# A whole macaron block in raw Bass: MoE FFN, causal 16-head attention, MoE FFN, with per-engine streams and hand-counted semaphores

A Trainium2 kernel in raw Bass, reviewed for correctness before it was run.

## The reference

~~~python
import numpy as np
import jax
import jax.numpy as jnp
def _softmax(x, axis=-1):
    return jax.nn.softmax(x, axis=axis)
def _gelu(x):
    return jax.nn.gelu(x, approximate=True)
def _silu(x):
    return jax.nn.silu(x)
def _sigmoid(x):
    return jax.nn.sigmoid(x)
def _layernorm(x, axis=-1, eps=1e-05):
    m = jnp.mean(x, axis=axis, keepdims=True)
    v = jnp.var(x, axis=axis, keepdims=True)
    return (x - m) / jnp.sqrt(v + eps)
def _scatter_add(tgt, idx, src, axis=0):
    return tgt.at[idx].add(src)
def _segment_sum(src, seg, n):
    return jax.ops.segment_sum(src, seg, n)
kernel_name = 'mk_macaron_d1_jaxref_r8_874586'
def setup_inputs(seed: int=0):
    np.random.seed(seed)
    _w = jnp.asarray
    def _L0_attn_setup():
        import jax, jax.numpy as jnp
        import numpy as np
        B, T, C = (64, 32, 128)
        N_HEAD, HEAD_SIZE, KV_RANK = (16, 64, 128)
        BLOCK_SIZE = 32
        key = jax.random.key(seed)
        ks = jax.random.split(key, 5)
        HD = N_HEAD * HEAD_SIZE
        def init(k, shape):
            fan_in = shape[0]
            bound = 1.0 / np.sqrt(fan_in)
            return jax.random.uniform(k, shape, jnp.float32, -bound, bound)
        return {'x': jax.random.normal(ks[0], (B, T, C), jnp.float32), 'w_kv_down': init(ks[1], (C, KV_RANK)), 'w_kv_up': init(ks[2], (KV_RANK, 2 * HD)), 'w_q': init(ks[3], (C, HD)), 'w_out': init(ks[4], (HD, C))}
    _L0_attn_in = _L0_attn_setup()
    def _L0_ffn_setup():
        import jax, jax.numpy as jnp
        import numpy as np
        D_MODEL = 128
        HIDDEN = 512
        NUM_EXPERTS = 8
        TOP_K = 2
        NUM_SHARED = 2
        def _gelu(x):
            return jax.nn.gelu(x, approximate=False)
        key = jax.random.key(seed)
        ks = jax.random.split(key, 12)
        s = 0.02
        return {'x': jax.random.normal(ks[0], (2, 256, D_MODEL), dtype=jnp.float32), 'rW': jax.random.normal(ks[1], (D_MODEL, NUM_EXPERTS), dtype=jnp.float32) * s, 'rb': jnp.zeros((NUM_EXPERTS,), dtype=jnp.float32), 'W1': jax.random.normal(ks[2], (NUM_EXPERTS, D_MODEL, HIDDEN), dtype=jnp.float32) * s, 'b1': jnp.zeros((NUM_EXPERTS, HIDDEN), dtype=jnp.float32), 'W2': jax.random.normal(ks[3], (NUM_EXPERTS, HIDDEN, D_MODEL), dtype=jnp.float32) * s, 'b2': jnp.zeros((NUM_EXPERTS, D_MODEL), dtype=jnp.float32), 'sW1': jax.random.normal(ks[4], (NUM_SHARED, D_MODEL, HIDDEN), dtype=jnp.float32) * s, 'sb1': jnp.zeros((NUM_SHARED, HIDDEN), dtype=jnp.float32), 'sW2': jax.random.normal(ks[5], (NUM_SHARED, HIDDEN, D_MODEL), dtype=jnp.float32) * s, 'sb2': jnp.zeros((NUM_SHARED, D_MODEL), dtype=jnp.float32)}
    _L0_ffn_in = _L0_ffn_setup()
    _d = {'L0_attn_x': _L0_attn_in['x'], 'L0_attn_w_kv_down': _L0_attn_in['w_kv_down'], 'L0_attn_w_kv_up': _L0_attn_in['w_kv_up'], 'L0_attn_w_q': _L0_attn_in['w_q'], 'L0_attn_w_out': _L0_attn_in['w_out'], 'L0_ffn_rW': _L0_ffn_in['rW'], 'L0_ffn_rb': _L0_ffn_in['rb'], 'L0_ffn_W1': _L0_ffn_in['W1'], 'L0_ffn_b1': _L0_ffn_in['b1'], 'L0_ffn_W2': _L0_ffn_in['W2'], 'L0_ffn_b2': _L0_ffn_in['b2'], 'L0_ffn_sW1': _L0_ffn_in['sW1'], 'L0_ffn_sb1': _L0_ffn_in['sb1'], 'L0_ffn_sW2': _L0_ffn_in['sW2'], 'L0_ffn_sb2': _L0_ffn_in['sb2']}
    _x0 = _d['L0_attn_x']
    _d['L0_attn_x'] = jax.random.normal(jax.random.fold_in(jax.random.key(seed), 1), (1, 2048, 128), dtype=_x0.dtype)
    del _x0
    return _d
def reference(L0_attn_x, L0_attn_w_kv_down, L0_attn_w_kv_up, L0_attn_w_q, L0_attn_w_out, L0_ffn_rW, L0_ffn_rb, L0_ffn_W1, L0_ffn_b1, L0_ffn_W2, L0_ffn_b2, L0_ffn_sW1, L0_ffn_sb1, L0_ffn_sW2, L0_ffn_sb2):
    def _L0_attn_ref(x, w_kv_down, w_kv_up, w_q, w_out):
        import jax, jax.numpy as jnp
        import numpy as np
        B, T, C = (64, 32, 128)
        N_HEAD, HEAD_SIZE, KV_RANK = (16, 64, 128)
        BLOCK_SIZE = 32
        Bx, Tx, Cx = x.shape
        HD = N_HEAD * HEAD_SIZE
        latent_kv = x @ w_kv_down
        kv = latent_kv @ w_kv_up
        k, v = (kv[..., :HD], kv[..., HD:])
        k = k.reshape(Bx, Tx, N_HEAD, HEAD_SIZE)
        v = v.reshape(Bx, Tx, N_HEAD, HEAD_SIZE)
        q = (x @ w_q).reshape(Bx, Tx, N_HEAD, HEAD_SIZE)
        scale = HEAD_SIZE ** (-0.5)
        att = jnp.einsum('bqhd,bkhd->bhqk', q, k) * scale
        causal = jnp.tril(jnp.ones((Tx, Tx), dtype=bool))
        att = jnp.where(causal, att, -jnp.inf)
        att = jax.nn.softmax(att, axis=-1)
        y = jnp.einsum('bhqk,bkhd->bqhd', att, v)
        y = y.reshape(Bx, Tx, HD)
        return y @ w_out
    def _L0_ffn_ref(x, rW, rb, W1, b1, W2, b2, sW1, sb1, sW2, sb2):
        import jax, jax.numpy as jnp
        import numpy as np
        D_MODEL = 128
        HIDDEN = 512
        NUM_EXPERTS = 8
        TOP_K = 2
        NUM_SHARED = 2
        def _gelu(x):
            return jax.nn.gelu(x, approximate=False)
        B, L, D = x.shape
        xf = x.reshape(-1, D)
        sh = _gelu(jnp.einsum('td,sdh->sth', xf, sW1) + sb1[:, None, :])
        shared = jnp.einsum('sth,shd->std', sh, sW2) + sb2[:, None, :]
        shared = shared.mean(axis=0)
        gates = xf @ rW + rb
        topk_vals, topk_idx = jax.lax.top_k(gates, TOP_K)
        topk_probs = jax.nn.softmax(topk_vals, axis=-1)
        onehot = topk_idx[:, :, None] == jnp.arange(NUM_EXPERTS)[None, None, :]
        w = jnp.sum(topk_probs[:, :, None] * onehot, axis=1)
        h = _gelu(jnp.einsum('td,edh->eth', xf, W1) + b1[:, None, :])
        y = jnp.einsum('eth,ehd->etd', h, W2) + b2[:, None, :]
        moe = jnp.einsum('te,etd->td', w, y)
        return (shared + moe).reshape(B, L, D)
    x = L0_attn_x
    x = x + 0.5 * _L0_ffn_ref(_layernorm(x, axis=-1), L0_ffn_rW, L0_ffn_rb, L0_ffn_W1, L0_ffn_b1, L0_ffn_W2, L0_ffn_b2, L0_ffn_sW1, L0_ffn_sb1, L0_ffn_sW2, L0_ffn_sb2)
    x = x + _L0_attn_ref(_layernorm(x, axis=-1), L0_attn_w_kv_down, L0_attn_w_kv_up, L0_attn_w_q, L0_attn_w_out)
    x = x + 0.5 * _L0_ffn_ref(_layernorm(x, axis=-1), L0_ffn_rW, L0_ffn_rb, L0_ffn_W1, L0_ffn_b1, L0_ffn_W2, L0_ffn_b2, L0_ffn_sW1, L0_ffn_sb1, L0_ffn_sW2, L0_ffn_sb2)
    return x
_drawn_inputs = setup_inputs
def setup_inputs(seed=0):
    import zlib
    import numpy as np
    out = dict(_drawn_inputs(seed))
    spreads = {'L0_ffn_rb': (0.0, 0.1),
     'L0_ffn_b1': (0.0, 0.465),
     'L0_ffn_b2': (0.0, 0.1),
     'L0_ffn_sb1': (0.0, 0.472),
     'L0_ffn_sb2': (0.0, 0.1)}
    factors = {'L0_attn_w_kv_down': 3.661,
     'L0_attn_w_kv_up': 3.688,
     'L0_attn_w_q': 8.0,
     'L0_attn_w_out': 3.715}
    for name, (base, spread) in spreads.items():
        noise = np.random.default_rng([zlib.crc32(name.encode()), seed]).standard_normal(out[name].shape)
        drawn = base * np.exp(spread * noise) if base else spread * noise
        out[name] = jnp.asarray(drawn.astype(out[name].dtype))
    for name, factor in factors.items():
        out[name] = (out[name] * factor).astype(out[name].dtype)
    return out
~~~

## The kernel

A first version; none has passed the check yet.

The kernel keeps the residual in SBUF and runs LayerNorm, the top-2-of-8 MoE with two shared experts, causal attention and the MoE again, with every engine's stream written by hand. First-layer FFN products and attention scores use float32r high/low splits to reach near-fp32 accuracy. The approximate row maximum is subtracted inside the score matmul through two extra contraction rows. Heads go in pairs A/B, so the next head's projections, splits and maxima overlap the current head's scores and weighting.

~~~python
from contextlib import ExitStack
import numpy as np
import concourse.bass as bass
from concourse import mybir
F32 = mybir.dt.float32
F32R = mybir.dt.float32r
BF16 = mybir.dt.bfloat16
ALU = mybir.AluOpType
ACT = mybir.ActivationFunctionType
AX = mybir.AxisListType
P = 128
BANK = 512
NEG = -1.0e30
BIG = 3.0e38
EPS = 1e-5
GQ = BANK // P
def head_steps(tiles):
    return [(g, j) for g in range(tiles // GQ) for j in range(GQ * g + GQ)]
def max_chunks(tiles):
    return [(i, c) for i in range(tiles) for c in range(i // GQ + 1)]
def macaron_kernel(nc, x, w_kv_down, w_kv_up, w_q, w_out, rW, rb, W1, b1, W2, b2, sW1, sb1, sW2, sb2, out):
    T, C = x.shape[1], x.shape[2]
    TILES = T // P
    GROUPS = T // BANK
    HD = w_q.shape[1]
    DH = 64
    PAIRS = HD // (2 * DH)
    E, _, HID = W1.shape
    S = sW1.shape[0]
    ALL = E + S
    HT = HID // P
    SCALE = float(DH) ** -0.5
    STEPS = head_steps(TILES)
    NS = len(STEPS)
    CHUNKS = max_chunks(TILES)
    NC = len(CHUNKS)
    MU = NC + 1
    assert C == P and TILES % GQ == 0 and NS % 4 == 0 and TILES * E == P
    UNIT_END = {STEPS.index((g, GQ * g + GQ - 1)): g for g in range(GROUPS)}
    CHUNK_FROM = {"A": 6, "B": 12}
    MAX_SLOT = {k: v + NC // 2 + 1 for k, v in CHUNK_FROM.items()}
    ROW_SLOT = {k: v + 1 for k, v in MAX_SLOT.items()}
    OUT_T = {13: 0, 15: 1, 27: 2}
    NORM_LAG = 2
    with ExitStack() as ctx:
        def sb(name, shape, dt=F32):
            return ctx.enter_context(nc.sbuf_tensor(name, shape, dt))
        def sem(name):
            return ctx.enter_context(nc.semaphore(name))
        bank = [ctx.enter_context(nc.psum_tensor(f"bank{i}", [P, BANK], F32)) for i in range(8)]
        resid = sb("resid", [P, TILES, P])
        xn = sb("xn", [P, TILES, P])
        latT = xn[:].rearrange("p a c -> p (a c)")
        xnT = sb("xnT", [P, T])
        xnT_hi = sb("xnT_hi", [P, T], F32R)
        xnT_lo = sb("xnT_lo", [P, T], F32R)
        qk_stage = sb("qk_stage", [P, 2, T])
        ypair = sb("ypair", [P, TILES, P])
        w1_hi = sb("w1_hi", [P, ALL, HID], F32R)
        w1_lo = sb("w1_lo", [P, ALL, HID], F32R)
        w2 = sb("w2", [P, ALL, HT, P])
        b1T = sb("b1T", [P, ALL, HT])
        b2_sb = sb("b2_sb", [E, P])
        sb2_all = sb("sb2_all", [P, S, P])
        rw_sb = sb("rw_sb", [P, E])
        rb_all = sb("rb_all", [P, E])
        hbuf = sb("hbuf", [P, 2 * HT, BANK])
        b1_rows = hbuf[0:ALL * HT, 2 * HT - 1, 0:P]
        stat = sb("stat", [P, 6, TILES])
        gate = sb("gate", [P, 8, TILES, E])
        rev = sb("rev", [P, E])
        wT = latT[0:E, :]
        minus_half = sb("minus_half", [P, TILES])
        ident = sb("ident", [P, P])
        ident_b = sb("ident_b", [P, P], BF16)
        mask_qk = sb("mask_qk", [P, P], BF16)
        mask_kq = sb("mask_kq", [P, P], BF16)
        wdown = sb("wdown", [P, P])
        wpair = sb("wpair", [P, 3, P])
        wo_pair = sb("wo_pair", [P, P])
        q_both = {"A": xnT_hi, "B": sb("q_both_B", [P, T], F32R)}
        q_hi_m = {h: sb(f"q_hi_m_{h}", [DH + 2, T], F32R) for h in "AB"}
        k_hi2 = {"A": xnT_lo, "B": sb("k_hi2_B", [P, T], F32R)}
        k_lo_1 = {h: sb(f"k_lo_1_{h}", [DH + 2, T], F32R) for h in "AB"}
        v_one = {h: sb(f"v_one_{h}", [P, TILES, DH + 1]) for h in "AB"}
        v_stage = hbuf[:, 5:7, :].rearrange("p a (b d) -> p (a b) d", d=DH)
        prob = hbuf[:, 0:4, :]
        yT = hbuf[:, 4, :]
        max_part = sb("max_part", [P, TILES, GROUPS])
        max_q = sb("max_q", [P, TILES])
        max_hi = sb("max_hi", [TILES, P], F32R)
        max_lo = sb("max_lo", [TILES, P], F32R)
        recip = sb("recip", [P, 2, GQ])
        HALF = {"A": (0, DH), "B": (DH, P)}
        OTHER = {"A": (DH, P), "B": (0, DH)}
        def w1_raw(e):
            if e < 2 * T // HID:
                return qk_stage[:].rearrange("p a t -> p (a t)")[:, e * HID:(e + 1) * HID]
            e -= 2 * T // HID
            return ypair[:].rearrange("p a t -> p (a t)")[:, e * HID:(e + 1) * HID]
        def max_bank(h, use):
            return bank[4 + ("AB".index(h) * MU + use) % 2]
        x_loaded, small_loaded, out_stored = sem("x_loaded"), sem("small_loaded"), sem("out_stored")
        w1_loaded = sem("w1_loaded")
        w2_loaded = sem("w2_loaded")
        pool_passed = sem("pool_passed")
        pool_step, consts_ready = sem("pool_step"), sem("consts_ready")
        dve_step = sem("dve_step")
        var_ready, rstd_ready, xn_ready = sem("var_ready"), sem("rstd_ready"), sem("xn_ready")
        xnT_mm, xnT_copied, xnT_split = sem("xnT_mm"), sem("xnT_copied"), sem("xnT_split")
        w1_hi_ready, w1_lo_ready = sem("w1_hi_ready"), sem("w1_lo_ready")
        gate_mm, gap_ready, gap_exp = sem("gate_mm"), sem("gap_ready"), sem("gap_exp")
        gate_ready, wT_mm, wT_copied, bias_mm = sem("gate_ready"), sem("wT_mm"), sem("wT_copied"), sem("bias_mm")
        b1_mm, b1T_ready = sem("b1_mm"), sem("b1T_ready")
        bias_read, rows_split, recip_done = (
            sem("bias_read"), sem("rows_split"), sem("recip_done"))
        h_mm, gelu_done, y_mm, y_added = sem("h_mm"), sem("gelu_done"), sem("y_mm"), sem("y_added")
        lat_mm, lat_copied = sem("lat_mm"), sem("lat_copied")
        wpair_loaded, wo_loaded = sem("wpair_loaded"), sem("wo_loaded")
        proj_mm, staged = sem("proj_mm"), sem("staged")
        hi_ready, v_ready, lo_ready, dup_loaded = sem("hi_ready"), sem("v_ready"), sem("lo_ready"), sem("dup_loaded")
        mx_mm, mx_read, max_ready = sem("mx_mm"), sem("mx_read"), sem("max_ready")
        rows_ready, rows_loaded = sem("rows_ready"), sem("rows_loaded")
        st_mm, exp_done, pv_mm, normed = sem("st_mm"), sem("exp_done"), sem("pv_mm"), sem("normed")
        yT_mm, yT_copied, op_mm, op_added = sem("yT_mm"), sem("yT_copied"), sem("op_mm"), sem("op_added")
        CR_GELU, CR_Y, CR_YA = HT, 2, 2
        CR_ST, CR_PV, CR_O, CR_MX, CR_OP = 2, 4, 2, 2, 1
        resid_flat = resid[:].rearrange("p a c -> p (a c)")
        x_tok = x.rearrange("o (a p) c -> p (o a) c", p=P)
        out_tok = out.rearrange("o (a p) c -> p (o a) c", p=P)
        block = ctx.enter_context(nc.Block())
        @block.sync
        def _(sp):
            sp.dma_start(resid[:], x_tok).then_inc(x_loaded, 16)
            sp.dma_start(rw_sb[:], rW).then_inc(small_loaded, 16)
            sp.dma_start(rb_all[:], rb.rearrange("(a e) -> a e", a=1).broadcast_to([P, E])).then_inc(small_loaded, 16)
            sp.dma_start(b1_rows[0:E * HT, :], b1.rearrange("e (h p) -> (e h) p", p=P)).then_inc(small_loaded, 16)
            sp.dma_start(b1_rows[E * HT:ALL * HT, :], sb1.rearrange("e (h p) -> (e h) p", p=P)).then_inc(small_loaded, 16)
            for e in range(ALL):
                src = W1[e] if e < E else sW1[e - E]
                sp.dma_start(w1_raw(e), src).then_inc(w1_loaded, 16)
            for s in range(S):
                sp.dma_start(sb2_all[:, s, :], sb2[s:s + 1, :].broadcast_to([P, P])).then_inc(small_loaded, 16)
            sp.dma_start(b2_sb[:], b2).then_inc(small_loaded, 16)
            sp.dma_start(wdown[:], w_kv_down).then_inc(small_loaded, 16)
            for e in range(ALL):
                src = W2[e] if e < E else sW2[e - E]
                sp.dma_start(w2[:, e, :, :], src.rearrange("(h p) d -> p h d", p=P)).then_inc(w2_loaded, 16)
            def load_wpair(pair):
                at = pair * P
                sp.dma_start(wpair[:, 0, :], w_q[:, bass.ds(at, P)]).then_inc(wpair_loaded, 16)
                sp.dma_start(wpair[:, 1, :], w_kv_up[:, bass.ds(at, P)]).then_inc(wpair_loaded, 16)
                sp.dma_start(wpair[:, 2, :], w_kv_up[:, bass.ds(at + HD, P)]).then_inc(wpair_loaded, 16)
            def duplicate(h, n):
                lo, hi = HALF[h]
                o_lo, o_hi = OTHER[h]
                sp.wait_ge(hi_ready, 2 * n + 1)
                sp.dma_start(k_hi2[h][o_lo:o_hi, :].bitcast(F32), k_hi2[h][lo:hi, :].bitcast(F32)).then_inc(dup_loaded, 16)
                sp.wait_ge(hi_ready, 2 * n + 2)
                sp.dma_start(q_hi_m[h][0:DH, :].bitcast(F32), q_both[h][lo:hi, :].bitcast(F32)).then_inc(dup_loaded, 16)
            def max_rows(h, n):
                sp.wait_ge(rows_ready, n + 1)
                sp.dma_start(q_hi_m[h][DH:DH + 1, :].bitcast(F32), max_hi[:].bitcast(F32)).then_inc(rows_loaded, 16)
                sp.dma_start(q_hi_m[h][DH + 1:DH + 2, :].bitcast(F32), max_lo[:].bitcast(F32)).then_inc(rows_loaded, 16)
            load_wpair(0)
            duplicate("A", 0)
            max_rows("A", 0)
            def pair_body(p, last=False):
                sp.wait_ge(op_added, GROUPS * p + CR_OP)
                sp.dma_start(wo_pair[:], w_out[bass.ds(p * P, P), :]).then_inc(wo_loaded, 16)
                if not last:
                    sp.wait_ge(proj_mm, 12 * p + 12)
                    load_wpair(p + 1)
                duplicate("B", 2 * p + 1)
                max_rows("B", 2 * p + 1)
                if not last:
                    duplicate("A", 2 * p + 2)
                    max_rows("A", 2 * p + 2)
            with sp.Fori(0, PAIRS - 1) as p:
                pair_body(p)
            pair_body(PAIRS - 1, last=True)
            sp.wait_ge(y_added, CR_YA + 2 * GROUPS * ALL)
            sp.dma_start(out_tok, resid[:]).then_inc(out_stored, 16)
            sp.wait_ge(out_stored, 16)
        @block.gpsimd
        def _(pool):
            pool.memset(ident[:], 0.0).then_inc(pool_step, 1)
            pool.memset(mask_qk[:], 0.0).then_inc(pool_step, 1)
            pool.memset(mask_kq[:], 0.0).then_inc(pool_step, 1)
            pool.memset(minus_half[:], -0.5).then_inc(pool_step, 1)
            pool.wait_ge(pool_step, 4)
            pool.affine_select(out=ident[:], in_=ident[:], compare_op=ALU.not_equal, fill=1.0, base=0,
                               pattern=[[-1, P]], channel_multiplier=1).then_inc(pool_step, 1)
            pool.affine_select(out=mask_qk[:], in_=mask_qk[:], compare_op=ALU.is_ge, fill=NEG, base=0,
                               pattern=[[-1, P]], channel_multiplier=1).then_inc(pool_step, 1)
            pool.affine_select(out=mask_kq[:], in_=mask_kq[:], compare_op=ALU.is_ge, fill=NEG, base=0,
                               pattern=[[1, P]], channel_multiplier=-1).then_inc(pool_step, 1)
            pool.wait_ge(pool_step, 7)
            for h in "AB":
                pool.memset(k_lo_1[h][DH:DH + 2, :].bitcast(F32), -1.0).then_inc(pool_step, 1)
                pool.wait_ge(pool_step, 8 + 2 * "AB".index(h))
                pool.memset(v_one[h][:, :, DH:DH + 1], 1.0).then_inc(pool_step, 1)
                pool.wait_ge(pool_step, 9 + 2 * "AB".index(h))
            for e in range(E):
                pool.memset(rev[:, e:e + 1], float(E - e)).then_inc(pool_step, 1)
            pool.wait_ge(pool_step, 11 + E)
            pool.tensor_copy(ident_b[:], ident[:]).then_inc(consts_ready, 1)
            def rstd(norm):
                pool.wait_ge(var_ready, norm + 1)
                pool.tensor_tensor(stat[:, 4, :], stat[:, 3, :], minus_half[:], ALU.pow).then_inc(rstd_ready, 1)
            def split_hi(h, n, pair):
                lo, hi = HALF[h]
                pool.wait_ge(staged, 12 * pair + 8)
                pool.sem_inc(pool_passed, 1)
                pool.tensor_copy(k_hi2[h][lo:hi, :], qk_stage[lo:hi, 1, :]).then_inc(hi_ready, 1)
                pool.wait_ge(hi_ready, 2 * n + 1)
                pool.sem_inc(pool_passed, 1)
                pool.tensor_copy(q_both[h][lo:hi, :], qk_stage[lo:hi, 0, :]).then_inc(hi_ready, 1)
                pool.wait_ge(hi_ready, 2 * n + 2)
                pool.sem_inc(pool_passed, 1)
            rstd(0)
            rstd(1)
            split_hi("A", 0, 0)
            def pair_body(p, last=False):
                pool.wait_ge(st_mm, 2 * NS * p + 1)
                split_hi("B", 2 * p + 1, p)
                pool.wait_ge(pv_mm, 2 * NS * p + CR_PV)
                pool.wait_ge(staged, 12 * p + 12)
                pool.sem_inc(pool_passed, 1)
                pool.tensor_copy(v_one["B"][:, :, 0:DH], v_stage[:]).then_inc(v_ready, 1)
                pool.wait_ge(v_ready, p + 1)
                pool.sem_inc(pool_passed, 1)
                if not last:
                    pool.wait_ge(st_mm, 2 * NS * p + NS)
                    split_hi("A", 2 * p + 2, p + 1)
            with pool.Fori(0, PAIRS - 1) as p:
                pair_body(p)
            pair_body(PAIRS - 1, last=True)
            rstd(2)
        @block.scalar
        def _(act):
            act.sem_inc(gelu_done, CR_GELU)
            act.sem_inc(exp_done, CR_ST)
            def copy_xnT(norm):
                for g in range(GROUPS):
                    act.wait_ge(xnT_mm, GROUPS * norm + g + 1)
                    act.activation(xnT[:, g * BANK:(g + 1) * BANK], bank[g][:], ACT.Copy).then_inc(xnT_copied, 1)
            def ffn(f):
                copy_xnT(2 * f)
                if f == 0:
                    for e in range(ALL):
                        act.wait_ge(w1_loaded, 16 * ALL)
                        act.activation(w1_hi[:, e, :], w1_raw(e), ACT.Copy).then_inc(w1_hi_ready, 1)
                act.wait_ge(gap_ready, f + 1)
                act.activation(gate[:, 7, :, 0], stat[:, 0, :], ACT.Exp).then_inc(gap_exp, 1)
                for g in range(GROUPS):
                    act.wait_ge(wT_mm, GROUPS * f + g + 1)
                    act.activation(wT[:, g * BANK:(g + 1) * BANK], bank[g][0:E, :], ACT.Copy).then_inc(wT_copied, 1)
                act.wait_ge(b1T_ready, 1)
                with act.Fori(0, GROUPS) as g:
                    for e in range(ALL):
                        y_at = (f * GROUPS + g) * ALL + e
                        act.wait_ge(y_mm, y_at - 2 + 1 + CR_Y)
                        for ht in range(HT):
                            act.wait_ge(h_mm, y_at * HT + ht + 1)
                            act.activation(hbuf[:, e % 2 * HT + ht, :], bank[ht][:], ACT.Gelu,
                                           bias=b1T[:, e, ht:ht + 1]).then_inc(gelu_done, 1)
            ffn(0)
            copy_xnT(1)
            for g in range(GROUPS):
                act.wait_ge(lat_mm, g + 1)
                act.activation(latT[:, g * BANK:(g + 1) * BANK], bank[4 + g][:], ACT.Copy).then_inc(lat_copied, 1)
            def stage(pair, k):
                act.wait_ge(proj_mm, 12 * pair + k + 1)
                src = bank[6 + k % 2]
                if k < 8:
                    act.activation(qk_stage[:, k // 4, k % 4 * BANK:(k % 4 + 1) * BANK], src[:], ACT.Copy)\
                       .then_inc(staged, 1)
                else:
                    tiles = slice(GQ * (k - 8), GQ * (k - 8) + GQ)
                    v = src[:].rearrange("p (a d) -> p a d", a=GQ)
                    act.activation(v_one["A"][:, tiles, 0:DH], v[:, :, 0:DH], ACT.Copy)
                    act.activation(v_stage[:, tiles, :], v[:, :, DH:P], ACT.Copy).then_inc(staged, 1)
            for k in range(12):
                stage(0, k)
            def copy_yT(p, g):
                act.wait_ge(yT_mm, GROUPS * p + g + 1)
                act.activation(yT, bank[6][:], ACT.Copy).then_inc(yT_copied, 1)
            def pair_body(p, last=False):
                for n in range(2 * NS):
                    s = n % NS
                    g, j = STEPS[s]
                    at = max(GQ * g, j)
                    width = (GQ * g + GQ - at) * P
                    act.wait_ge(st_mm, 2 * NS * p + n + 1)
                    act.wait_ge(pv_mm, 2 * NS * p + n + 1)
                    act.activation(prob[:, n % 4, 0:width], bank[n % 2][:, 0:width], ACT.Exp, scale=SCALE)\
                       .then_inc(exp_done, 1)
                    if n >= NS:
                        if s < 12 and not last:
                            if s == 0:
                                act.wait_ge(hi_ready, 4 * p + 4)
                                act.wait_ge(lo_ready, 4 * p + 4)
                            if s == 8:
                                act.wait_ge(v_ready, p + 1)
                            stage(p + 1, s)
                        if s in OUT_T:
                            copy_yT(p, OUT_T[s])
                copy_yT(p, GROUPS - 1)
            with act.Fori(0, PAIRS - 1) as p:
                pair_body(p)
            pair_body(PAIRS - 1, last=True)
            ffn(1)
        @block.vector
        def _(dve):
            step = [0]
            def link(ins):
                step[0] += 1
                ins.then_inc(dve_step, 1)
                dve.wait_ge(dve_step, step[0])
            def over_channels(ap):
                return ap.rearrange("p (a o) -> p a o", o=1).broadcast_to([P, TILES, P])
            def over_experts(ap):
                return ap.rearrange("p (a o) -> p a o", o=1).broadcast_to([P, TILES, E])
            def norm(n):
                link(dve.reduce_sum(stat[:, 1, :], resid[:], axis=AX.X))
                link(dve.tensor_scalar(stat[:, 2, :], stat[:, 1, :], 1.0 / C, None, ALU.mult))
                link(dve.tensor_tensor(xn[:], resid[:], over_channels(stat[:, 2, :]), ALU.subtract))
                square = xnT[:].rearrange("p (a c) -> p a c", c=P)
                link(dve.tensor_tensor(square, xn[:], xn[:], ALU.mult))
                link(dve.reduce_sum(stat[:, 1, :], square, axis=AX.X))
                dve.tensor_scalar(stat[:, 3, :], stat[:, 1, :], 1.0 / C, EPS, ALU.mult, ALU.add).then_inc(var_ready, 1)
                dve.wait_ge(rstd_ready, n + 1)
                dve.tensor_tensor(xn[:], xn[:], over_channels(stat[:, 4, :]), ALU.mult).then_inc(xn_ready, 1)
            def split_xnT(n):
                dve.wait_ge(xnT_copied, GROUPS * (n + 1))
                link(dve.tensor_copy(xnT_hi[:], xnT[:]))
                dve.tensor_tensor(xnT_lo[:], xnT[:], xnT_hi[:].bitcast(F32), ALU.subtract).then_inc(xnT_split, 1)
            def ffn(f):
                norm(2 * f)
                split_xnT(2 * f)
                if f == 0:
                    for e in range(ALL):
                        dve.wait_ge(w1_hi_ready, e + 1)
                        dve.tensor_tensor(w1_lo[:, e, :], w1_raw(e), w1_hi[:, e, :].bitcast(F32), ALU.subtract)\
                           .then_inc(w1_lo_ready, 1)
                G, EQ, KEY, OH1, G2, OH2, W, TMP = range(8)
                dve.wait_ge(gate_mm, f + 1)
                gates = bank[4][:, 0:TILES * E].rearrange("p (a e) -> p a e", e=E)
                rb_b = rb_all[:].rearrange("p (o e) -> p o e", o=1).broadcast_to([P, TILES, E])
                rev_b = rev[:].rearrange("p (o e) -> p o e", o=1).broadcast_to([P, TILES, E])
                link(dve.tensor_tensor(gate[:, G], gates, rb_b, ALU.add))
                for src, best, onehot in ((G, 1, OH1), (G2, 2, OH2)):
                    if src == G2:
                        link(dve.scalar_tensor_tensor(out=gate[:, G2], in0=gate[:, OH1], scalar=-BIG,
                                                      in1=gate[:, G], op0=ALU.mult, op1=ALU.add))
                    link(dve.reduce_max(stat[:, best, :], gate[:, src], axis=AX.X))
                    link(dve.tensor_tensor(gate[:, EQ], gate[:, src], over_experts(stat[:, best, :]), ALU.is_equal))
                    link(dve.tensor_tensor(gate[:, KEY], gate[:, EQ], rev_b, ALU.mult))
                    link(dve.reduce_max(stat[:, 5, :], gate[:, KEY], axis=AX.X))
                    link(dve.tensor_tensor(gate[:, onehot], gate[:, KEY], over_experts(stat[:, 5, :]), ALU.is_equal))
                dve.tensor_tensor(stat[:, 0, :], stat[:, 2, :], stat[:, 1, :], ALU.subtract).then_inc(gap_ready, 1)
                dve.wait_ge(gap_exp, f + 1)
                ex = gate[:, TMP, :, 0]
                link(dve.tensor_scalar(stat[:, 3, :], ex, 1.0, None, ALU.add))
                link(dve.reciprocal(stat[:, 5, :], stat[:, 3, :]))
                link(dve.tensor_scalar(stat[:, 1, :], stat[:, 5, :], 0.5, None, ALU.mult))
                link(dve.tensor_tensor(stat[:, 2, :], ex, stat[:, 1, :], ALU.mult))
                link(dve.tensor_tensor(gate[:, EQ], gate[:, OH1], over_experts(stat[:, 1, :]), ALU.mult))
                link(dve.tensor_tensor(gate[:, KEY], gate[:, OH2], over_experts(stat[:, 2, :]), ALU.mult))
                dve.tensor_tensor(gate[:, W], gate[:, EQ], gate[:, KEY], ALU.add).then_inc(gate_ready, 1)
                if f == 0:
                    dve.wait_ge(b1_mm, 1)
                    dve.tensor_copy(b1T[:].rearrange("p e h -> p (e h)"), bank[5][:, 0:ALL * HT]).then_inc(b1T_ready, 1)
                    dve.wait_ge(small_loaded, 16 * (6 + S))
                    link(dve.tensor_tensor(sb2_all[:, 0, :], sb2_all[:, 0, :], sb2_all[:, 1, :], ALU.add))
                shared = sb2_all[:, 0:1, :].broadcast_to([P, TILES, P])
                link(dve.scalar_tensor_tensor(out=resid[:], in0=shared, scalar=0.5 / S, in1=resid[:],
                                              op0=ALU.mult, op1=ALU.add))
                for g in range(GROUPS):
                    dve.wait_ge(bias_mm, GROUPS * f + g + 1)
                    part = resid_flat[:, g * BANK:(g + 1) * BANK]
                    dve.tensor_tensor(part, bank[6 + g % 2][:], part, ALU.add).then_inc(bias_read, 1)
                dve.wait_ge(bias_read, GROUPS * (f + 1))
                dve.wait_ge(gate_ready, f + 1)
                with dve.Fori(0, GROUPS) as g:
                    for e in range(ALL):
                        y_at = (f * GROUPS + g) * ALL + e
                        dve.wait_ge(y_mm, y_at + 1 + CR_Y)
                        dve.wait_ge(y_added, y_at + CR_YA)
                        for t in range(GQ):
                            part = resid[:, bass.ds(g * GQ + t, 1), :].rearrange("p o c -> p (o c)")
                            weight = 0.5 / S if e >= E else \
                                gate[:, W, bass.ds(g * GQ + t, 1), e:e + 1].rearrange("p o e -> p (o e)")
                            ins = dve.scalar_tensor_tensor(
                                out=part, in0=bank[6 + e % 2][:, t * P:(t + 1) * P], scalar=weight, in1=part,
                                op0=ALU.mult, op1=ALU.add)
                        ins.then_inc(y_added, 1)
                dve.wait_ge(y_added, (f + 1) * GROUPS * ALL + CR_YA)
            dve.sem_inc(y_added, CR_YA)
            dve.sem_inc(normed, CR_O)
            dve.sem_inc(mx_read, CR_MX)
            dve.sem_inc(op_added, CR_OP)
            dve.wait_ge(x_loaded, 16)
            dve.wait_ge(consts_ready, 1)
            ffn(0)
            norm(1)
            link(dve.memset(max_part[:], -BIG))
            def split_lo(h, n):
                lo, hi = HALF[h]
                o_lo, o_hi = OTHER[h]
                dve.wait_ge(hi_ready, 2 * n + 1)
                dve.tensor_tensor(k_lo_1[h][0:DH, :], qk_stage[lo:hi, 1, :], k_hi2[h][lo:hi, :].bitcast(F32),
                                  ALU.subtract).then_inc(lo_ready, 1)
                dve.wait_ge(hi_ready, 2 * n + 2)
                dve.tensor_tensor(q_both[h][o_lo:o_hi, :], qk_stage[lo:hi, 0, :], q_both[h][lo:hi, :].bitcast(F32),
                                  ALU.subtract).then_inc(lo_ready, 1)
            def reduce_chunk(h, n, c):
                i, part = CHUNKS[c]
                width = min(BANK, (i + 1) * P - part * BANK)
                dve.wait_ge(mx_mm, MU * n + c + 1)
                dve.reduce_max(max_part[:, i, part:part + 1], max_bank(h, c)[:, 0:width], axis=AX.X)\
                   .then_inc(mx_read, 1)
            def reduce_last(n):
                dve.wait_ge(mx_read, MU * n + NC + CR_MX)
                dve.reduce_max(max_q[:], max_part[:], axis=AX.X).then_inc(max_ready, 1)
            def split_rows(h, n, first=False):
                src = max_bank(h, NC)[0:TILES, 0:P]
                dve.wait_ge(mx_mm, MU * n + NC + 1)
                if not first:
                    dve.wait_ge(rows_loaded, 32 * n)
                dve.tensor_copy(max_hi[:], src).then_inc(rows_split, 1)
                dve.wait_ge(rows_split, n + 1)
                dve.tensor_tensor(max_lo[:], src, max_hi[:].bitcast(F32), ALU.subtract).then_inc(mx_read, 1)
                dve.wait_ge(mx_read, MU * n + MU + CR_MX)
                dve.sem_inc(rows_ready, 1)
            def normalise(p, head, g):
                u = GROUPS * head + g
                last_step = NS * head + STEPS.index((g, GQ * g + GQ - 1))
                o = bank[2 + u % 2][:, 0:GQ * (DH + 1)].rearrange("p (a d) -> p a d", d=DH + 1)
                dve.wait_ge(pv_mm, 2 * NS * p + last_step + 1 + CR_PV)
                dve.reciprocal(recip[:, u % 2, :], o[:, :, DH]).then_inc(recip_done, 1)
                dve.wait_ge(recip_done, 2 * GROUPS * p + u + 1)
                r = recip[:, u % 2, :].rearrange("p (a o) -> p a o", o=1).broadcast_to([P, GQ, DH])
                dve.tensor_tensor(ypair[:, GQ * g:GQ * g + GQ, DH * head:DH * head + DH], o[:, :, 0:DH], r, ALU.mult)\
                   .then_inc(normed, 1)
            def add_out(p, g):
                dve.wait_ge(op_mm, GROUPS * p + g + 1)
                part = resid_flat[:, g * BANK:(g + 1) * BANK]
                dve.tensor_tensor(part, bank[7][:], part, ALU.add).then_inc(op_added, 1)
            split_lo("A", 0)
            for c in range(NC):
                reduce_chunk("A", 0, c)
            reduce_last(0)
            split_rows("A", 0, first=True)
            def pair_body(p, last=False):
                for n in range(2 * NS):
                    s, head = n % NS, n // NS
                    here, nxt = "AB"[head], "BA"[head]
                    number = 2 * p + 1 + head
                    if not (last and head == 1):
                        if s == (0, 8)[head]:
                            split_lo(nxt, number)
                        for c in range(2 * (s - CHUNK_FROM[here]), 2 * (s - CHUNK_FROM[here]) + 2):
                            if 0 <= c < NC:
                                reduce_chunk(nxt, number, c)
                        if s == MAX_SLOT[here]:
                            reduce_last(number)
                        if s == ROW_SLOT[here]:
                            split_rows(nxt, number)
                    ended = n - NORM_LAG
                    if ended >= 0 and ended % NS in UNIT_END:
                        normalise(p, ended // NS, UNIT_END[ended % NS])
                    if head == 1 and s - 1 in OUT_T:
                        add_out(p, OUT_T[s - 1])
                normalise(p, 1, GROUPS - 1)
                add_out(p, GROUPS - 1)
            with dve.Fori(0, PAIRS - 1) as p:
                pair_body(p)
            pair_body(PAIRS - 1, last=True)
            dve.wait_ge(op_added, GROUPS * PAIRS + CR_OP)
            ffn(1)
        @block.tensor
        def _(pe):
            pe.sem_inc(y_mm, CR_Y)
            pe.sem_inc(pv_mm, CR_PV)
            def three_pass(dst, l_hi, l_lo, r_hi, r_lo):
                pe.matmul(dst, l_hi, r_hi, start=True, stop=False)
                pe.matmul(dst, l_hi, r_lo, start=False, stop=False)
                return pe.matmul(dst, l_lo, r_hi, start=False, stop=True)
            def transpose_xn(n):
                pe.wait_ge(xn_ready, n + 1)
                for g in range(GROUPS):
                    for t in range(GQ):
                        ins = pe.transpose(bank[g][:, t * P:(t + 1) * P], xn[:, g * GQ + t, :], ident[:])
                    ins.then_inc(xnT_mm, 1)
            def ffn(f):
                transpose_xn(2 * f)
                pe.wait_ge(xnT_copied, GROUPS * (2 * f + 1))
                if f == 0:
                    pe.wait_ge(small_loaded, 16 * (6 + S))
                    pe.transpose(bank[5][:, 0:ALL * HT], b1_rows, ident[0:ALL * HT, 0:ALL * HT]).then_inc(b1_mm, 1)
                for t in range(TILES):
                    ins = pe.matmul(bank[4][:, t * E:(t + 1) * E], xnT[:, t * P:(t + 1) * P], rw_sb[:],
                                    start=True, stop=True)
                ins.then_inc(gate_mm, 1)
                pe.wait_ge(gate_ready, f + 1)
                for g in range(GROUPS):
                    for t in range(GQ):
                        ins = pe.transpose(bank[g][0:E, t * P:(t + 1) * P], gate[:, 6, g * GQ + t, :], ident[:])
                    ins.then_inc(wT_mm, 1)
                pe.wait_ge(wT_copied, GROUPS * (f + 1))
                for g in range(GROUPS):
                    if g >= 2:
                        pe.wait_ge(bias_read, GROUPS * f + g - 1)
                    for t in range(GQ):
                        tile = g * GQ + t
                        ins = pe.matmul(bank[6 + g % 2][:, t * P:(t + 1) * P], wT[:, tile * P:(tile + 1) * P],
                                        b2_sb[:], start=True, stop=True)
                    ins.then_inc(bias_mm, 1)
                pe.wait_ge(bias_read, GROUPS * (f + 1))
                pe.wait_ge(xnT_split, f + 1)
                if f == 0:
                    pe.wait_ge(w1_lo_ready, ALL)
                    pe.wait_ge(w2_loaded, 16 * ALL)
                def second_layer(g, e):
                    y_at = (f * GROUPS + g) * ALL + e
                    pe.wait_ge(gelu_done, y_at * HT + HT + CR_GELU)
                    pe.wait_ge(y_added, y_at - 2 + 1 + CR_YA)
                    for t in range(GQ):
                        for ht in range(HT):
                            ins = pe.matmul(bank[6 + e % 2][:, t * P:(t + 1) * P],
                                            hbuf[:, e % 2 * HT + ht, t * P:(t + 1) * P], w2[:, e, ht, :],
                                            start=ht == 0, stop=ht == HT - 1)
                    ins.then_inc(y_mm, 1)
                with pe.Fori(0, GROUPS) as g:
                    x_hi = xnT_hi[:, bass.ds(g * BANK, BANK)]
                    x_lo = xnT_lo[:, bass.ds(g * BANK, BANK)]
                    for e in range(ALL):
                        for ht in range(HT):
                            at = ((f * GROUPS + g) * ALL + e) * HT + ht
                            pe.wait_ge(gelu_done, at - HT + 1 + CR_GELU)
                            cols = slice(ht * P, (ht + 1) * P)
                            three_pass(bank[ht][:], w1_hi[:, e, cols], w1_lo[:, e, cols], x_hi, x_lo)\
                                .then_inc(h_mm, 1)
                        if e >= 1:
                            second_layer(g, e - 1)
                    second_layer(g, ALL - 1)
            pe.wait_ge(consts_ready, 1)
            ffn(0)
            transpose_xn(1)
            pe.wait_ge(xnT_copied, 2 * GROUPS)
            pe.wait_ge(y_added, GROUPS * ALL + CR_YA)
            for g in range(GROUPS):
                pe.matmul(bank[4 + g][:], wdown[:], xnT[:, g * BANK:(g + 1) * BANK], start=True, stop=True)\
                  .then_inc(lat_mm, 1)
            pe.wait_ge(lat_copied, GROUPS)
            def project(pair, k):
                dst = bank[6 + k % 2]
                if k == 0:
                    pe.wait_ge(wpair_loaded, 48 * pair + 48)
                if k < 8:
                    src = xnT if k < 4 else latT
                    pe.matmul(dst[:], wpair[:, k // 4, :], src[:, k % 4 * BANK:(k % 4 + 1) * BANK],
                              start=True, stop=True).then_inc(proj_mm, 1)
                else:
                    for t in range(GQ):
                        tile = GQ * (k - 8) + t
                        ins = pe.matmul(dst[:, t * P:(t + 1) * P], latT[:, tile * P:(tile + 1) * P], wpair[:, 2, :],
                                        start=True, stop=True)
                    ins.then_inc(proj_mm, 1)
            def max_chunk(h, n, c):
                i, part = CHUNKS[c]
                lo, hi = HALF[h]
                width = min(BANK, (i + 1) * P - part * BANK)
                diagonal = part == i // GQ
                dst = max_bank(h, c)
                pe.wait_ge(mx_read, MU * n + c - 2 + 1 + CR_MX)
                ins = pe.matmul(dst[:, 0:width], q_both[h][lo:hi, i * P:(i + 1) * P],
                                k_hi2[h][lo:hi, part * BANK:part * BANK + width], start=True, stop=not diagonal)
                if diagonal:
                    ins = pe.matmul(dst[:, width - P:width], ident_b[:], mask_qk[:], start=False, stop=True)
                ins.then_inc(mx_mm, 1)
            def max_transpose(h, n):
                pe.wait_ge(max_ready, n + 1)
                pe.wait_ge(mx_read, MU * n + NC - 2 + 1 + CR_MX)
                pe.transpose(max_bank(h, NC)[0:TILES, 0:P], max_q[:], ident[:]).then_inc(mx_mm, 1)
            for k in range(12):
                if k >= 2:
                    pe.wait_ge(staged, k - 1)
                project(0, k)
            pe.wait_ge(hi_ready, 2)
            for c in range(NC):
                max_chunk("A", 0, c)
            max_transpose("A", 0)
            def scores(p, n):
                head, s = n // NS, n % NS
                h = "AB"[head]
                g, j = STEPS[s]
                at = max(GQ * g, j)
                width = (GQ * g + GQ - at) * P
                keys, queries = slice(j * P, (j + 1) * P), slice(at * P, at * P + width)
                diagonal = j >= GQ * g
                dst = bank[n % 2]
                if s == 0:
                    number = 2 * p + head
                    pe.wait_ge(lo_ready, 2 * number + 2)
                    pe.wait_ge(dup_loaded, 32 * number + 32)
                    pe.wait_ge(rows_loaded, 32 * number + 32)
                pe.wait_ge(exp_done, 2 * NS * p + n - 2 + 1 + CR_ST)
                pe.matmul(dst[:, 0:width], k_hi2[h][:, keys], q_both[h][:, queries], start=True, stop=False)
                ins = pe.matmul(dst[:, 0:width], k_lo_1[h][:, keys], q_hi_m[h][:, queries],
                                start=False, stop=not diagonal)
                if diagonal:
                    ins = pe.matmul(dst[:, 0:P], ident_b[:], mask_kq[:], start=False, stop=True)
                ins.then_inc(st_mm, 1)
            def weigh(p, n):
                head, s = n // NS, n % NS
                g, j = STEPS[s]
                at = max(GQ * g, j)
                u = GROUPS * head + g
                if j == 0:
                    pe.wait_ge(normed, 2 * GROUPS * p + u - 2 + 1 + CR_O)
                if s == 0 and head == 1:
                    pe.wait_ge(v_ready, p + 1)
                if s == 0 and head == 0:
                    pe.wait_ge(staged, 12 * p + 12)
                pe.wait_ge(exp_done, 2 * NS * p + n + 1 + CR_ST)
                for i in range(at, GQ * g + GQ):
                    t = i - GQ * g
                    ins = pe.matmul(bank[2 + u % 2][:, t * (DH + 1):(t + 1) * (DH + 1)],
                                    prob[:, n % 4, (i - at) * P:(i - at + 1) * P], v_one["AB"[head]][:, j, :],
                                    start=j == 0 and t == 0, stop=j == i, skip_group_check=True)
                ins.then_inc(pv_mm, 1)
            def out_transpose(p, g):
                pe.wait_ge(normed, 2 * GROUPS * p + GROUPS + g + 1 + CR_O)
                for t in range(GQ):
                    ins = pe.transpose(bank[6][:, t * P:(t + 1) * P], ypair[:, g * GQ + t, :], ident[:])
                ins.then_inc(yT_mm, 1)
            def out_project(p, g):
                pe.wait_ge(yT_copied, GROUPS * p + g + 1)
                pe.wait_ge(op_added, GROUPS * p + g + CR_OP)
                for t in range(GQ):
                    ins = pe.matmul(bank[7][:, t * P:(t + 1) * P], yT[:, t * P:(t + 1) * P], wo_pair[:],
                                    start=True, stop=True)
                ins.then_inc(op_mm, 1)
            def pair_body(p, last=False):
                for n in range(2 * NS):
                    s, head = n % NS, n // NS
                    here, nxt = "AB"[head], "BA"[head]
                    number = 2 * p + 1 + head
                    scores(p, n)
                    if not (last and head == 1):
                        if head == 1 and s < 12:
                            if s == 1:
                                pe.wait_ge(op_added, GROUPS * p + CR_OP)
                            if s >= 2:
                                pe.wait_ge(staged, 12 * p + 12 + s - 1)
                            project(p + 1, s)
                        if s == CHUNK_FROM[here]:
                            pe.wait_ge(hi_ready, 2 * number + 2)
                        for c in range(2 * (s - CHUNK_FROM[here]), 2 * (s - CHUNK_FROM[here]) + 2):
                            if 0 <= c < NC:
                                max_chunk(nxt, number, c)
                        if s == ROW_SLOT[here]:
                            max_transpose(nxt, number)
                    if n >= 1:
                        weigh(p, n - 1)
                    if head == 1:
                        if s == 13:
                            if not last:
                                pe.wait_ge(staged, 12 * p + 24)
                            pe.wait_ge(wo_loaded, 16 * p + 16)
                        if s in OUT_T:
                            out_transpose(p, OUT_T[s])
                        if s - 1 in OUT_T:
                            out_project(p, OUT_T[s - 1])
                weigh(p, 2 * NS - 1)
                out_transpose(p, GROUPS - 1)
                out_project(p, GROUPS - 1)
            with pe.Fori(0, PAIRS - 1) as p:
                pair_body(p)
            pair_body(PAIRS - 1, last=True)
            ffn(1)
_INS = ["L0_attn_x", "L0_attn_w_kv_down", "L0_attn_w_kv_up", "L0_attn_w_q", "L0_attn_w_out", "L0_ffn_rW",
        "L0_ffn_rb", "L0_ffn_W1", "L0_ffn_b1", "L0_ffn_W2", "L0_ffn_b2", "L0_ffn_sW1", "L0_ffn_sb1",
        "L0_ffn_sW2", "L0_ffn_sb2"]
def kernel(**inputs):
    import concourse.bacc as _bacc
    from concourse.bass_utils import run_bass_kernel_spmd as _run
    nc = _bacc.Bacc("TRN2", target_bir_lowering=False, num_devices=1)
    arrays, args = {}, []
    for name in _INS:
        a = np.ascontiguousarray(inputs[name])
        arrays[f"in_{name}"] = a
        args.append(nc.dram_tensor(f"in_{name}", a.shape, mybir.dt.from_np(a.dtype), kind="ExternalInput").ap())
    shape = inputs["L0_attn_x"].shape
    args.append(nc.dram_tensor("out_x", shape, F32, kind="ExternalOutput").ap())
    macaron_kernel(nc, *args)
    r = _run(nc, [arrays], core_ids=[0])
    return r.results[0]["out_x"]
~~~

## The check

The check is the build for the chip, then a run in the instruction-level simulator with its race detector on. The run must end, and the outputs must be finite and agree with the reference within bounds. The ways it can end:

A. it passes
B. a data race: two accesses to the same memory (SBUF, PSUM or DRAM) that nothing orders, a PSUM bank conflict among them
C. a semaphore race: a wait that different increments can meet, or an increment or clear that is not ordered with a wait and can change what the wait sees
D. deadlock or hang: instructions wait on each other for ever, whether the build finds the cycle, the simulator stops, or the run times out
E. NaN or inf turns up in an output or on the way
F. wrong values: finite, but they differ from the reference by more than the check allows
G. a read of memory that was never written or still holds another tile's data, or an access out of bounds
H. the build refuses the kernel: no space, an operand or instruction that the hardware rules do not allow, or a check of the builder such as low-precision accumulation
I. the chip stops the program with an error

## The review, before the run

Sizes: TILES=16, GROUPS=4, PAIRS=8, ALL=10, NS=40, NC=40, MU=41. Unit ends fall at steps 3, 11, 23 and 39.

**Space.** The SBUF tensors sum to 212,384 bytes per partition. The Trainium skill's SBUF page gives about 208 KiB (about 212,800) after the DMA scratch, so about 400 bytes remain. It fits, but barely. All eight PSUM banks are taken.

**Score and PV banks.**
- `scores` needs `exp_done` ≥ 80p+n+1, which with credit 2 is exp(n-2).
- Exp needs `pv_mm` ≥ 80p+n+1, which with credit 4 is weigh(n-4). That frees `prob[n%4]`, and 80 is a multiple of 4.
- `weigh` needs `normed` for unit u-2, so DVE and PE never share bank 2 or 3.
- Only `j == 0 and t == 0` starts a group. The written-bits of the other three column slices are then clear, so they overwrite first and accumulate afterwards, as the skill's PSUM page describes.

**Max banks.** MU is odd, and `max_bank` keeps alternating across heads: A ends on bank 4 and B starts on 5. Use 41n+c waits for read 41n+c-2. `split_rows` raises `mx_read` only after its second PSUM read.

**Banks 6 and 7.**
- `project` waits for stage k-2, and s==1 waits for the last `op_added`.
- s==13 waits for `staged` 12p+24 before `out_transpose`.
- `out_project(g)` precedes `out_transpose(g+1)`, so bank 6 and `yT` are free.

**Aliased SBUF.**
- `qk_stage` is rewritten only after `hi_ready` and `lo_ready` reach 4p+4, when both heads' splits are done.
- `v_stage` waits for `v_ready`. `v_one["A"]` is rewritten at n=48, when weigh(44) is done.
- `b1_rows` in `hbuf` is consumed before `b1T_ready` lets Gelu in.
- `wT` and `latT` reuse `xn` only after the PE transposes. `w1_raw` in `qk_stage`/`ypair` is read before `w1_lo_ready` lets PE go on.
- `q_both["A"]` and `k_hi2["A"]` reuse `xnT_hi`/`xnT_lo`. Pool writes them after `staged`, behind PE's first FFN. DMA and DVE write only the opposite partition half from the one `max_chunk` reads.

**DMA semaphores.** `small_loaded` has 6+S=8 transfers and waits for all. `dup_loaded` and `rows_loaded` are awaited at the full 32 per head. The next head's transfers start only after PE or DVE has passed the earlier wait, so increments cannot mix. `wpair` is reloaded after `proj_mm` 12p+12.

**Deadlock.** DVE blocks at head-1 step 14 on `op_mm`. PE reaches `out_project` there needing only chunks read at step 13. `max_transpose` at 28/34 needs DVE's step 27/33, whose inputs PE has already issued. After `wo` and `wpair`, SP's order (duplicate B, rows B, duplicate A, rows A) matches production order. No cycle was found.

**FFN counts.** `gelu_done`, `y_mm` and `y_added` credits match 4, 2 and 2 in both calls. SP's last `y_added` wait is 82 = 2+80. DVE's dependent chains use `link` or a named semaphore; `add_out` is ordered through `op_added` and `op_mm`.

**Numerics.** Scores are k_hi·q_hi + k_hi·q_lo + k_lo·q_hi minus the split maximum; only lo·lo is lost. The max error cancels in the normalisation. Masks are finite, and each row keeps its diagonal key. The router runs in fp32, ties go to the lowest index, and the 0.5 factors and both biases are correct. A near-tie flip in the second router is possible but unlikely.

**Least trust: what the builder accepts.**
- `max_rows` copies [16,128] onto [1,2048]. The element order is right, but the shapes differ.
- `k_lo_1` rows 64–65 and `q_hi_m` are written as F32 through `bitcast`, then read as float32r.
- The mask matmul closes a group on a subset of its columns.
- The scalar pointer `gate[:, W, bass.ds(...)]` has a register offset.
- The margin of about 400 bytes also belongs here.

None of these contradicts a rule seen, and every traced ordering closes.

Chances: A 0.57, B 0.09, C 0.03, D 0.04, E 0.01, F 0.08, G 0.03, H 0.14, I 0.01
Forecast: A

## The result

The version passed the check.

## Why

The pass fits the orders traced below. No earlier try and no run with a part left out is shown, so every slip named here is not run.

**Head B's operands across pairs.** Pool rewrites `k_hi2["B"]` and `q_both["B"]` for each pair.
- The wait inside `split_hi`, `pool.wait_ge(staged, 12 * pair + 8)`, is met during head B of the pair before, when PE still reads both buffers.
- The line that closes this is `pool.wait_ge(st_mm, 2 * NS * p + 1)`. The first score product of pair p stands behind every score product of pair p-1 in PE's stream.
- Without it Pool could overwrite keys and queries in use.

**Probability slots.** `prob[:, n % 4, 0:width]` has four slots.
- ACT waits `pv_mm` ≥ 80p+n+1 with a credit of 4, so weighing n-4 is done.
- 2·NS = 80 is a multiple of 4, so the slot order carries over the pair edge.
- A credit of 5 would make this wait name weighing n-5, which is not the slot's last reader. The `st_mm` wait beside it would still cover n-4, because PE issues weighing n-2 before score n.

**Weighted sums in one bank.** Four column slices share a bank, and only `start=j == 0 and t == 0` clears its written-bits.
- At j = 0 the loop runs over all four t, so each slice overwrites once and accumulates afterwards.
- With `start=j == 0`, slices 1 to 3 would each clear the bits again. Slices 0 to 2 would then lose their first key block at j = 1, giving wrong finite values; in group 0 only slices 1 and 2 would, since slice 0 gets no product after j = 0.
- `normed` for unit u-2 keeps the next group out of a bank still being read.

**Maximum banks.** Each head makes 41 uses, and `("AB".index(h) * MU + use) % 2` keeps them alternating over the head edge.
- The wait on `mx_read` asks for use c-2, which is the previous holder of that bank.
- `split_rows` raises `mx_read` only on its second PSUM read.
- The head edge has a second guard. PE waits for `rows_loaded` at step 0 before the next head's chunks, and those rows exist only after `split_rows`.

**Shared staging.** `qk_stage` serves both heads.
- ACT waits for `hi_ready` and `lo_ready` of 4p+4 before rewriting it, which is 2(2p+1)+2, the end of B's splits.
- `v_stage` waits for `v_ready` at p+1.
- `v_one["A"]` is rewritten at n = 48, where the `pv_mm` wait already covers weighing 44, past head A's last at 39.

**Progress.** Every wait found asks for something its producer issues earlier in its own stream or reaches without the waiter. DVE waits at head-1 step 14 for `op_mm`. PE's chunks 4 and 5 at that step need only reads 2 and 3, which DVE makes at step 13.

**Numbers.** The score keeps hi·hi, hi·lo and lo·hi. The maximum comes from hi·hi alone, but the same value is subtracted from every key of a query and cancels in the division by the ones-column sum. It need only lie near the true maximum.

**Space.** The tensors sum to 212,384 bytes per partition, and the build took them.

**Not settled.** The output's distance from the bound is not shown, nor how close any router gate came to a tie. Which waits are indispensable is not shown either; several are covered twice. Nothing waits on `pool_passed`, and nothing shown tells what it is for.

## On a chip

The Trainium skill's ScalarE page measures `exp` up to 165 ULP off on trn2; the error against the bound, and a near-tie in the second router, stay open for a chip. Nothing shown says how closely the simulator's float32r rounding, Gelu and Pool `pow` follow the chip. No chip run is shown.

## The review in hindsight

The forecast was right. The deciding step was to count each reuse with real numbers across the loop edge: 80 as a multiple of 4 for `prob`, 41 uses per head for the maximum banks, and 4p+4 for `qk_stage`. It then played PE against DVE at step 14 and at the row slots, instead of trusting that the waits looked plentiful.

Putting the most doubt on what the builder accepts was reasonable, since no rule shown settles the [16,128] to [1,2048] copy or the group closed on part of its columns. The pass settles it for this build.

There is one real gap. For `q_both` and `k_hi2` the review argued the first write, "behind PE's first FFN", and the halves. It did not name `pool.wait_ge(st_mm, 2 * NS * p + 1)`, the line that protects head B's copies from pair to pair. The conclusion stood, but that suspicion was closed with less than the code offers. It also did not mention `pool_passed`, which is raised repeatedly and never awaited.

## What to carry to other kernels

In a software-pipelined loop with hand-counted semaphores, check each reused buffer at the loop edge: the wait's threshold minus its credit must name the previous holder of the same slot or a later use, unless another wait covers it, and the uses per trip must keep the slot rotation in phase. When a producer for the next trip runs early, look for the wait on the last reader of the previous trip; a wait on the new data alone need not protect the old. Where several accumulation groups are open at once in a PSUM bank and quadrant, no product after the first one issued there may clear the written-bits, and each group needs its own columns.
